# A change to a kernel

A Trainium2 kernel in raw Bass. Each change is traced through the code before it is run; then its result is given, and at the end why.

## The inputs

From the reference program:

~~~python
kernel_name = 'mk_gnn_preln_d2_gnn_r8_7b1fc5'
~~~

The reference program's inputs, by name, type and shape:

~~~text
x: float32 [6250, 96]
src: int32 [206250]
dst: int32 [206250]
edge_attr_96: float32 [206250, 96]
L0_gnn_W1: float32 [96, 192]
L0_gnn_b1: float32 [192]
L0_gnn_W2: float32 [192, 96]
L0_gnn_b2: float32 [96]
L0_gnn_eps: float32 [1]
L1_gnn_qW: float32 [96, 96]
L1_gnn_kW: float32 [96, 96]
L1_gnn_vW: float32 [96, 96]
~~~

## The kernel

This version passes the check below. Parts that the changes do not touch are left out, as marked.

~~~python
from contextlib import ExitStack
import numpy as np
import concourse.bass as bass
from concourse import mybir
from concourse.alu_op_type import AluOpType as ALU
F32 = mybir.dt.float32
F16 = mybir.dt.float16
BF16 = mybir.dt.bfloat16
I32 = mybir.dt.int32
ACT = mybir.ActivationFunctionType
AX = mybir.AxisListType
P = 128
N = 6250
D = 96
HID = 192
HEADS, DH = 4, 24
E = 206250
NT = -(-N // P)
NP = NT * P
TAIL = N - (NT - 1) * P
EP, EC = 110, 1875
G = 8
NG = NP // G
GPB = P // G
K = 3
WIN = K * P
QG = 32 // G
RING = 8
AHEAD = 4
CODE = G * NT
GP = 98
GQ = NG // GP
SC = 7
NS = NT // SC
CW = 448
NC_ = NP // CW
CT = CW // 4
LN_EPS = 1e-5
CLIP = 10.0
EXP_HI = float(np.exp(10.0))
EXP_LO = float(np.exp(-10.0))
GTILES = E // P
GREST = E - GTILES * P
PAIRS = [[(0, 0), (0, 1), (1, 0), (1, 1), (0, 2)], [(2, 0), (1, 2), (2, 1), (2, 2)]]
ROWS = [len(p) * DH for p in PAIRS]
def build(nc, x, src, dst, attr, W1, b1, W2, b2, eps, qW, kW, vW, out):
    ctx = ExitStack()
    with ctx:
        def dram(name, shape, dt):
            return nc.dram_tensor(name, shape, dt).ap()
# ... lines 51 to 58 left out
        qp_d = [dram(f"q{m}_d", [ROWS[m], HEADS, NP], BF16) for m in range(2)]
        kp_d = [dram(f"k{m}_d", [ROWS[m], HEADS, NP], BF16) for m in range(2)]
        v_d = dram("v_d", [NT, P, P], F32)
        flag_i = ctx.enter_context(nc.sbuf_tensor("flag_i", [1, 1], I32))
        start_i = ctx.enter_context(nc.sbuf_tensor("start_i", [1, NG], I32))
        ident = ctx.enter_context(nc.sbuf_tensor("ident", [P, P], F32))
        ones = ctx.enter_context(nc.sbuf_tensor("ones", [P, P], F32))
# ... lines 66 to 69 left out
def tools(nc, ctx):
    def sb(name, shape, dt):
        return ctx.enter_context(nc.sbuf_tensor(name, shape, dt))
    def ps(name, shape, dt=F32):
        return ctx.enter_context(nc.psum_tensor(name, shape, dt))
    def sem(name):
        return ctx.enter_context(nc.semaphore(name))
    return sb, ps, sem
# ... lines 78 to 87 left out
        sb, ps, sem = tools(nc, ctx)
# ... lines 89 to 106 left out
        cnt = sb("cnt", [GP, GQ], F32)
# ... lines 108 to 126 left out
        def _(sp):
            sp.dma_start(dstt[:], dst.rearrange("(p c) -> p c", c=EC)).then_inc(ids_in, 16)
            sp.dma_start(srct[:], src.rearrange("(p c) -> p c", c=EC)).then_inc(ids_in, 16)
            d2 = dst.rearrange("(p c) -> p c", c=EC)
            with nc.allow_non_contiguous_dma(reason="110 ids"):
                sp.dma_start(nexti[0:EP - 1, :], d2[1:EP, 0:1]).then_inc(small_in, 16)
            with nc.allow_non_contiguous_dma(reason="110 ids"):
                sp.dma_start(lasti[:, :], d2[:, EC - 1:EC].rearrange("p c -> c p")).then_inc(bnd_in, 16)
            sp.wait_ge(start_ready, 1)
            for q in range(GQ):
                with nc.allow_non_contiguous_dma(reason="98 numbers"):
                    sp.dma_start(start_d[0:1, q * GP:(q + 1) * GP].rearrange("a p -> p a"),
                                 start[:, q:q + 1]).then_inc(start_out, 16)
            sp.wait_ge(start_out, 16 * GQ)
            sp.dma_start(srow[:, 0:NG], start_d[:, 0:NG]).then_inc(srow_in, 16)
            sp.wait_ge(rec_ready, 1)
            sp.dma_start(rec_d.rearrange("(p c) k -> p c k", c=EC), rec[:, :, :]).then_inc(rec_out, 16)
            sp.wait_ge(rec_out, 16)
        @block.scalar
        def _(act):
            act.wait_ge(memset_done, 1)
            act.dma_start(xn[:, 0:NT - 1, :],
                          x[0:(NT - 1) * P, :].rearrange("(t p) f -> p t f", p=P)).then_inc(x_in, 16)
            act.dma_start(xn[0:TAIL, NT - 1, :], x[(NT - 1) * P:N, :]).then_inc(x_in, 16)
            act.wait_ge(x_in, 32)
            act.dma_start(xp_d.rearrange("(t p) f -> p t f", p=P), xn[:, :, :]).then_inc(x_out, 16)
            act.wait_ge(sqrt_in, 1)
            act.activation(rstd[:, :], rstd[:, :], ACT.Sqrt).then_inc(sqrt_out, 1)
            act.wait_ge(h_ready, 1)
            act.dma_start(h_d.rearrange("(t p) f -> p t f", p=P), xn[:, :, :]).then_inc(h_out, 16)
            act.wait_ge(h_out, 16)
        @block.gpsimd
        def _(pool):
            pool.memset(ident[:], 0.0).then_inc(pool_done, 1)
            pool.memset(ones[:], 1.0).then_inc(consts, 1)
            pool.iota(thr_i[:], pattern=[[GP * G, GQ]], base=0, channel_multiplier=G).then_inc(consts, 1)
            pool.wait_ge(pool_done, 1)
            pool.affine_select(out=ident[:], in_=ident[:], compare_op=ALU.not_equal, fill=1.0, base=0,
                               pattern=[[-1, P]], channel_multiplier=1).then_inc(consts, 1)
            pool.wait_ge(at_ready, 1)
            for q in range(GQ):
                pool.indirect_dma_start(
                    out=row[:, q, :], out_offset=None, in_=dst.rearrange("(p c) -> p c", c=EC),
                    in_offset=bass.IndirectOffsetOnAxis(ap=at_i[:, q:q + 1], axis=0),
                ).then_inc(rows_in, 16)
            pool.wait_ge(rows_in, 16 * GQ)
        @block.tensor
        def _(pe):
            pe.wait_ge(consts, 3)
            pe.wait_ge(lastf_ready, 1)
            pe.matmul(lastp[:, :], ones[0:1, 0:GP], lastf[:, :], start=True, stop=True).then_inc(lastp_ready, 1)
            pe.wait_ge(bad_ready, 1)
            pe.matmul(badp[:, 0:1], ones[0:EP, 0:1], bad[:, 0:1], start=True, stop=True).then_inc(badp_ready, 1)
# ... lines 180 to 241 left out
def edges(nc, src, dst, attr, h_d, aggr_d, rec_d, count_d, flag_i, start_i, ident, ones):
    count_rows = count_d[0:NP * NP, :].rearrange("(r c) o -> r (c o)", c=NP)
    ctx = ExitStack()
    with ctx:
        sb, ps, sem = tools(nc, ctx)
# ... lines 247 to 282 left out
        acc = ps("acc", [P, 2, 512])
# ... lines 284 to 297 left out
        SLICES = [range(13 * gi // GPB, 13 * (gi + 1) // GPB) for gi in range(GPB)]
        FIRST_SLICE = next(gi for gi in range(GPB) if SLICES[gi])
        def tiles_of(batch):
            return range(4 * batch, min(4 * batch + 4, NT))
# ... lines 302 to 321 left out
                def store(st, par):
                    rows = bass.ds(st * P if isinstance(st, int) else sp.snap(st * P), P)
                    sp.wait_ge(rows_ready, st + 1)
                    for piece in range(4):
                        cols = slice(piece * (NP // 4), (piece + 1) * (NP // 4))
                        sp.dma_start(count_rows[rows, cols], rowsT[:, par, cols]
                                     ).then_inc(rows_out[par], 16)
# ... lines 329 to 383 left out
                def store(st, par):
                    pool.wait_ge(rows_ready, st + 1)
                    pool.wait_ge(aggr_out, 16 * st)
                    pool.tensor_tensor(aggr[:, :], sums[:, par, 0, :], sums[:, par, 1, :], ALU.add).then_inc(sum_step, 1)
                    pool.wait_ge(sum_step, 2 * st + 1)
                    pool.tensor_tensor(aggr[:, :], aggr[:, :], sums[:, par, 2, :], ALU.add).then_inc(sum_step, 1)
                    pool.wait_ge(sum_step, 2 * st + 2)
                    pool.tensor_tensor(aggr[:, :], aggr[:, :], sums[:, par, 3, :], ALU.add).then_inc(summed, 1)
                    pool.wait_ge(summed, st + 3)
                    pool.dma_start(aggr_d[bass.ds(st * P, P), :], aggr[:, :]).then_inc(aggr_out, 16)
# ... lines 394 to 411 left out
                def add(t):
                    pool.wait_ge(g_idx_ready, 2 * t + 1)
                    pool.tensor_tensor(carrier[:, 1:2], carrier[:, 0:1], carrier[:, 0:1], ALU.add
                                       ).then_inc(g_carrier, 1)
                    pool.indirect_dma_start(out=g_h[:, :], out_offset=None, in_=h_d,
                                            in_offset=bass.IndirectOffsetOnAxis(ap=g_idx[:, 0:1], axis=0),
                                            ).then_inc(g_h_in, 16)
                    pool.wait_ge(g_idx_ready, 2 * t + 2)
                    pool.tensor_tensor(carrier[:, 2:3], carrier[:, 0:1], carrier[:, 0:1], ALU.add
                                       ).then_inc(g_carrier, 1)
                    pool.indirect_dma_start(out=aggr_d, out_offset=bass.IndirectOffsetOnAxis(ap=g_idx[:, 1:2], axis=0),
                                            in_=g_sum[:, :], in_offset=None, compute_op=ALU.add).then_inc(g_out, 16)
                    pool.indirect_dma_start(out=count_d, out_offset=bass.IndirectOffsetOnAxis(ap=g_idx[:, 2:3], axis=0),
                                            in_=g_cnt[:, :], in_offset=None, compute_op=ALU.add).then_inc(g_out, 16)
                    pool.wait_ge(g_carrier, 2 * t + 3)
                    pool.wait_ge(g_out, (t + 1) * 32)
# ... lines 428 to 517 left out
        def _(act):
            fast = act.value_load(flag_i[0:1, 0:1], min_val=0, max_val=1)
            with act.If(fast == 1):
                act.nop().then_inc(tp_used, 2)
                act.dma_start(hf[:, :, :], h_d.rearrange("(t p) f -> p t f", p=P)).then_inc(h_in, 16)
                def rows(st, par, batch):
                    tiles = tiles_of(batch)
                    n = st * 13 + batch
                    act.wait_ge(tp_ready, n + 1)
                    act.activation(rowsT[:, par, 4 * batch * P:(4 * batch + len(tiles)) * P],
                                   tp[:, batch % 2 if par == 0 else (batch + 1) % 2, 0:len(tiles) * P],
                                   ACT.Copy).then_inc(tp_used, 1)
                def finish(st, par):
                    act.wait_ge(tp_ready, (st + 1) * 13)
                    act.wait_ge(summed, st + 1)
                    act.activation(sums[:, par, :, :].rearrange("p a f -> p (a f)"), acc[:, par, 0:4 * D],
                                   ACT.Copy).then_inc(rows_ready, 1)
                def copies(b, par, has_stage):
                    for gi in range(GPB):
                        g = b * GPB + gi
                        act.wait_ge(grp_ready, g + 1)
                        act.activation(slab[:, par, :, gi * G:(gi + 1) * G].rearrange("p t d -> p d t"),
                                       grp[:, gi % 4, 0:CODE].rearrange("p (d t) -> p d t", t=NT),
                                       ACT.Copy).then_inc(slab_part, 1)
                        if has_stage:
                            if gi == 0:
                                act.wait_ge(rows_out[1 - par], 32 * (b - 1 - (1 - par)))
                            for batch in SLICES[gi]:
                                rows(b - 1, 1 - par, batch)
                    if has_stage:
                        finish(b - 1, 1 - par)
                def last(st):
                    act.wait_ge(rows_out[0], 64 * (st // 2))
                    for batch in range(13):
                        rows(st, 0, batch)
                    finish(st, 0)
                all_blocks(act, copies, last)
            with act.Else():
                act.nop()
        @block.tensor
        def _(pe):
            fast = pe.value_load(flag_i[0:1, 0:1], min_val=0, max_val=1)
            pe.wait_ge(set_done, 1)
            with pe.If(fast == 1):
                pe.nop().then_inc(group_done, RING)
                pe.wait_ge(consts, 1)
                def turn(st, par, batch):
                    n = st * 13 + batch
                    pe.wait_ge(tp_used, n + 1)
                    tiles = tiles_of(batch)
                    bank = batch % 2 if par == 0 else (batch + 1) % 2
                    for j, t in enumerate(tiles):
                        pe.matmul(acc[:, par, 0:3 * D], slab[:, par, t, :],
                                  hpart[:, t, :, :].rearrange("p a f -> p (a f)"),
                                  start=(t == 0), stop=(t == NT - 1), skip_group_check=True)
                        last = pe.matmul(tp[:, bank, j * P:(j + 1) * P], slab[:, par, t, :], ident16[:, :],
                                         start=True, stop=True)
                    last.then_inc(tp_ready, 1)
                def products(b, par, has_stage):
                    for gi in range(GPB):
                        g, slot, s = b * GPB + gi, gi % RING, gi % 2
                        pe.wait_ge(oh_ready, g + 1)
                        if gi >= 4 or has_stage:
                            pe.wait_ge(slab_part, g - 3)
                        for k in range(K):
                            last = pe.matmul(grp[:, gi % 4, 0:CODE], lane_oh[:, s, k, :], code_oh[:, s, k, :],
                                             start=(k == 0), stop=(k == K - 1))
                        last.then_inc(grp_ready, 1)
                        if gi == 0 and has_stage:
                            pe.wait_ge(rows_ready, b - 1)
                        pe.wait_ge(attr_in[slot], 16 * (GPB // RING * b + gi // RING + 1))
                        rows32 = slice(gi // QG * 32, gi // QG * 32 + 32)
                        for k in range(K):
                            last = pe.matmul(acc[rows32, par, 3 * D:4 * D], dst_oh[:, s, k, :], attr_w[:, slot, k, :],
                                             start=(gi % QG == 0 and k == 0), stop=(gi % QG == QG - 1 and k == K - 1),
                                             skip_group_check=True)
                        last.then_inc(group_done, 1)
                        if has_stage:
                            if gi == FIRST_SLICE:
                                pe.wait_ge(slab_part, b * GPB)
                            for batch in SLICES[gi]:
                                turn(b - 1, 1 - par, batch)
                def last_stage(st):
                    pe.wait_ge(slab_part, NG)
                    for batch in range(13):
                        turn(st, 0, batch)
                all_blocks(pe, products, last_stage)
            with pe.Else():
                def match(t):
                    pe.wait_ge(g_keys_in, t + 1)
                    for c in range(2):
                        last = pe.matmul(grp[:, 0, c * P:(c + 1) * P], g_keys[:, c, :], ident[:, :],
                                         start=True, stop=True)
                    last.then_inc(g_keysT, 1)
                    pe.wait_ge(g_m_ready, t + 1)
                    pe.matmul(acc[:, 0, 0:D], g_eq[:, 0, :], g_attr[:, :], start=True, stop=True).then_inc(g_summed, 1)
                with pe.Fori(0, GTILES) as t:
                    match(t)
                match(GTILES)
def nodes(nc, xp_d, W1, b1, W2, b2, eps, qW, kW, vW, h_d, aggr_d, xh_d, parts_d, kp_d, qp_d, v_d, ident, ones):
    ctx = ExitStack()
    W = SC * P
    with ctx:
        sb, ps, sem = tools(nc, ctx)
# ... lines 622 to 635 left out
        xh = sb("xh", [P, SC, D], F32)
# ... lines 637 to 652 left out
        NSP, NPOOL = 2, 2
        block = ctx.enter_context(nc.Block())
        halves = ((0, 4), (4, 3))
        def pack(eng, s, which):
            cols = bass.ds((s - 1) * W if isinstance(s, int) else eng.snap((s - 1) * W), W)
            eng.wait_ge(pool_out, 16 * NPOOL * s)
            for m in range(2):
                for slot, pair in enumerate(PAIRS[m]):
# ... lines 661 to 665 left out
        def _(sp):
            sp.dma_start(w1[:, :], W1).then_inc(w_in, 16)
            sp.dma_start(w2[:, :, :], W2.rearrange("(a p) n -> p a n", a=2)).then_inc(w_in, 16)
            with nc.allow_non_contiguous_dma(reason="192 numbers"):
                sp.dma_start(b1c[:, :], b1.rearrange("(a p) -> p a", a=2)).then_inc(w_in, 16)
            sp.dma_start(b2r[:, :], b2.rearrange("(a n) -> a n", a=1)).then_inc(w_in, 16)
            for n, w in enumerate((qW, kW, vW)):
                sp.dma_start(qkv[:, n, :], w).then_inc(w_in, 16)
            sp.dma_start(eps1[:, :], eps.rearrange("(a n) -> a n", a=1).to_broadcast([P, 1])).then_inc(w_in, 16)
            def load(s):
                rows = bass.ds(s * W if isinstance(s, int) else sp.snap(s * W), W)
                if not isinstance(s, int):
                    sp.wait_ge(x1_s, s)
                sp.dma_start(xt[:, :, :], xp_d[rows, :].rearrange("(t p) f -> p t f", p=P)).then_inc(in_s, 16)
                sp.dma_start(ht[:, :, :], h_d[rows, :].rearrange("(t p) f -> p t f", p=P)).then_inc(in_s, 16)
                sp.dma_start(at[:, :, :], aggr_d[rows, :].rearrange("(t p) f -> p t f", p=P)).then_inc(in_s, 16)
            load(0)
            with sp.Fori(1, NS) as s:
                load(s)
                pack(sp, s, 0)
            pack(sp, NS, 0)
            sp.wait_ge(packed[0], 16 * 9 * NS)
        @block.gpsimd
        def _(pool):
            pool.memset(vt[:, :, :, :], 0.0).then_inc(vt_set, 1)
            pool.wait_ge(vt_set, 1)
            pool.memset(vt[:, :, :, DH:DH + 1], 1.0).then_inc(vt_set, 1)
            def store(s):
                rows = bass.ds(s * W if isinstance(s, int) else pool.snap(s * W), W)
                pool.wait_ge(xh_s, s + 1)
                pool.dma_start(xh_d[rows, :].rearrange("(t p) f -> p t f", p=P), xh[:, :, :]).then_inc(sp_out, 16)
                pool.wait_ge(v_s, 2 * (s + 1))
                pool.dma_start(v_d[bass.ds(s * SC, SC), :, :].rearrange("t p c -> p t c"),
                               vt[:, :, :, :].rearrange("p t h c -> p t (h c)")).then_inc(sp_out, 16)
                for i in range(2):
                    pool.wait_ge(parts_s, 2 * s + i + 1)
                    pool.dma_start(parts_d[i, :, :, rows], parts[:, i, :, :]).then_inc(pool_out, 16)
            store(0)
            with pool.Fori(1, NS) as s:
                pack(pool, s, 1)
                store(s)
            pack(pool, NS, 1)
            pool.wait_ge(sp_out, 16 * NSP * NS)
            pool.wait_ge(packed[1], 16 * 9 * NS)
        @block.tensor
        def _(pe):
            pe.wait_ge(w_in, 128)
            with pe.Fori(0, NS) as s:
                pe.wait_ge(in_s, 48 * (s + 1))
                for c, (first, n) in enumerate(halves):
                    for j in range(n):
                        last = pe.transpose(pt[:, c, j * P:(j + 1) * P], at[:, first + j, :], ident[:, :])
                    last.then_inc(aT_p, 1)
                pe.wait_ge(parts_s, 2 * s)
                pe.wait_ge(aT_s, 2 * (s + 1))
                for a, bank in enumerate((pa, pb)):
                    for c in range(2):
                        pe.matmul(bank[:, c, 0:CW], w1[:, a * D:(a + 1) * D], aT[:, c * CW:(c + 1) * CW],
                                  start=True, stop=True).then_inc(hid_p, 1)
                pe.wait_ge(hid_s, 4 * (s + 1))
                pe.wait_ge(v_s, 2 * s)
                for c, (first, n) in enumerate(halves):
                    for j in range(n):
                        o, t = pm[:, c, j, 0:D], first + j
                        pe.matmul(o, ones[0:1, :], b2r[:, :], start=True, stop=False)
                        pe.matmul(o, hid[:, 0, t * P:(t + 1) * P], w2[:, 0, :], start=False, stop=False)
                        last = pe.matmul(o, hid[:, 1, t * P:(t + 1) * P], w2[:, 1, :], start=False, stop=True)
                    last.then_inc(mlp_p, 1)
                pe.wait_ge(h2_s, s + 1)
                for c, (first, n) in enumerate(halves):
                    for j in range(n):
                        last = pe.transpose(pt[:, c, j * P:(j + 1) * P], cen[:, first + j, :], ident[:, :])
                    last.then_inc(h2T_p, 1)
                pe.wait_ge(h2T_s, 2 * (s + 1))
                for n, (bank, done) in enumerate(((pa, q_p), (pb, k_p))):
                    for c in range(2):
                        last = pe.matmul(bank[:, c, 0:CW], qkv[:, n, :], h2T[:, c * CW:(c + 1) * CW],
                                         start=True, stop=True)
                    last.then_inc(done, 1)
                for c, (first, n) in enumerate(halves):
                    for j in range(n):
                        last = pe.matmul(pm[:, c, j, 0:D], h2T[:, (first + j) * P:(first + j + 1) * P],
                                         qkv[:, 2, :], start=True, stop=True)
                    last.then_inc(v_p, 1)
        @block.scalar
        def _(act):
            act.wait_ge(w_in, 128)
            act.wait_ge(vt_set, 2)
            with act.Fori(0, NS) as s:
                for c, (first, n) in enumerate(halves):
                    act.wait_ge(aT_p, 2 * s + c + 1)
                    act.activation(aT[:, first * P:(first + n) * P], pt[:, c, 0:n * P], ACT.Copy).then_inc(aT_s, 1)
                for a, bank in enumerate((pa, pb)):
                    for c in range(2):
                        act.wait_ge(hid_p, 4 * s + 2 * a + c + 1)
                        act.activation(hid[:, a, c * CW:(c + 1) * CW], bank[:, c, 0:CW], ACT.Relu,
                                       bias=b1c[:, a:a + 1]).then_inc(hid_s, 1)
                act.wait_ge(var_s, s + 1)
                act.activation(rstd[:, :], rstd[:, :], ACT.Sqrt).then_inc(std_s, 1)
                for c, (first, n) in enumerate(halves):
                    act.wait_ge(h2T_p, 2 * s + c + 1)
                    act.activation(h2T[:, first * P:(first + n) * P], pt[:, c, 0:n * P], ACT.Copy).then_inc(h2T_s, 1)
                act.wait_ge(sp_out, 16 * NSP * s)
                for c, (first, n) in enumerate(halves):
                    act.wait_ge(v_p, 2 * s + c + 1)
                    act.activation(vt[:, first:first + n, :, 0:DH],
                                   pm[:, c, 0:n, 0:D].rearrange("p t (h d) -> p t h d", h=HEADS),
                                   ACT.Copy).then_inc(v_s, 1)
        @block.vector
        def _(dve):
            dve.wait_ge(w_in, 128)
            dve.tensor_scalar(eps1[:, :], eps1[:, :], 1.0, None, ALU.add).then_inc(step_s, 1)
            dve.wait_ge(step_s, 1)
            with dve.Fori(0, NS) as s:
                STEPS = 17
# ... lines 781 to 798 left out
                step(dve.tensor_reduce(rstd[:, :], sq[:, :, :], axis=AX.X, op=ALU.add))
                dve.tensor_scalar(rstd[:, :], rstd[:, :], 1.0 / D, LN_EPS, ALU.mult, ALU.add).then_inc(var_s, 1)
                dve.wait_ge(std_s, s + 1)
                step(dve.reciprocal(rstd[:, :], rstd[:, :]))
                step(dve.tensor_tensor(cen[:, :, :], cen[:, :, :],
                                       rstd[:, :].unsqueeze(2).to_broadcast([P, SC, D]), ALU.mult))
                dve.tensor_scalar(cen[:, :, :], cen[:, :, :], 0.0, None, ALU.max).then_inc(h2_s, 1)
                dve.wait_ge(h2_s, s + 1)
                dve.wait_ge(sp_out, 16 * NSP * s)
                dve.wait_ge(pool_out, 16 * NPOOL * s)
                dve.tensor_tensor(xh[:, :, :], x1[:, :, :], cen[:, :, :], ALU.add).then_inc(xh_s, 1)
                for i, (bank, done) in enumerate(((pa, q_p), (pb, k_p))):
                    dve.wait_ge(done, s + 1)
                    p3 = parts[:, i, :, :].rearrange("p a (c n) -> p a c n", c=2)
                    l2 = left[:, :].rearrange("p (c n) -> p c n", c=2)
# ... lines 814 to 819 left out
def attention(nc, count_d, xh_d, kp_d, qp_d, v_d, ident, out):
    ctx = ExitStack()
    GJ = 7
    FIRST = [0] + [GJ + (GJ - 1) * k for k in range(8)]
    GROUPS = len(FIRST) - 1
    assert FIRST[-1] == NT
    R = 3
    CREDIT = R
    with ctx:
        sb, ps, sem = tools(nc, ctx)
        cnt = sb("counts", [P, 2, GJ, CW], F32)
        kb = [sb(f"kb{m}", [ROWS[m], 2, HEADS, GJ * P], BF16) for m in range(2)]
        vb = sb("vb", [P, 2, GJ, P], F32)
        qb = [sb(f"qb{m}", [ROWS[m], HEADS, CW], BF16) for m in range(2)]
        wa = sb("wa", [P, R + 1, 2, CW], F32)
        wb = sb("wb", [P, R + 1, 2, CW], F32)
        ten = sb("ten", [P, 1], F32)
        accs = sb("accs", [P, CW], F32)
        xh = sb("xh3", [CT, 4, D], F32)
        den = sb("den", [CT, 4, HEADS, 1], F32)
        res = sb("res", [CT, 4, HEADS, DH], F32)
        sc = ps("sc", [P, 3, 2, 512])
        acc = ps("acc3", [P, 512])
        tq = ps("tq", [CT, 4, P])
        q_in, xh_in = sem("q_in"), sem("xh_in")
        t_in = [sem("t_in0"), sem("t_in1")]
        sc_a, sc_b, clip_a, clip_b = sem("sc_a"), sem("sc_b"), sem("clip_a"), sem("clip_b")
        exp_a, exp_b, w_a, w_b, pv_done = sem("exp_a"), sem("exp_b"), sem("w_a"), sem("w_b"), sem("pv_done")
        ten_set, acc_out, tq_ready, den_s, o_ready, o_out = (sem(n) for n in (
            "ten_set", "acc_out", "tq_ready", "den_s", "o_ready", "o_out"))
        rows = count_d[0:NP * NP, :].rearrange("(r c) o -> r (c o)", c=NP)
        block = ctx.enter_context(nc.Block())
        def ring(t):
            return R if t == NT - 1 else t % R
        def vector_clips(t):
            return t % 3 == 2
        def place(t):
            k = max(k for k in range(GROUPS) if FIRST[k] <= t)
            return k, k % 2, t - FIRST[k]
        @block.sync
        def _(sp):
            def chunk(c):
                cols = bass.ds(c * CW if isinstance(c, int) else sp.snap(c * CW), CW)
                if not isinstance(c, int):
                    sp.wait_ge(sc_a, c * NT)
                    sp.wait_ge(sc_b, c * NT)
                for m in range(2):
                    sp.dma_start(qb[m][:, :, :], qp_d[m][:, :, cols]).then_inc(q_in, 16)
                for k in range(GROUPS):
                    first, n = FIRST[k], FIRST[k + 1] - FIRST[k]
                    if k >= 2:
                        sp.wait_ge(pv_done, c * NT + FIRST[k - 1] + CREDIT)
                    elif not isinstance(c, int):
                        sp.wait_ge(pv_done, (c - 1) * NT + FIRST[GROUPS + k - 1] + CREDIT)
                    s = k % 2
                    for m in range(2):
                        sp.dma_start(kb[m][:, s, :, 0:n * P], kp_d[m][:, :, first * P:(first + n) * P]
                                     ).then_inc(t_in[s], 16)
                    sp.dma_start(cnt[:, s, 0:n, :], rows[first * P:(first + n) * P, cols]
                                 .rearrange("(j p) s -> p j s", p=P)).then_inc(t_in[s], 16)
                    sp.dma_start(vb[:, s, 0:n, :], v_d[first:first + n, :, :].rearrange("j p c -> p j c")
                                 ).then_inc(t_in[s], 16)
                    if k == 2:
                        if not isinstance(c, int):
                            store(c - 1, CT)
                        sp.dma_start(xh[:, :, :], xh_d[cols, :].rearrange("(t p) f -> p t f", p=CT)
                                     ).then_inc(xh_in, 16)
            def store(c, last):
                sp.wait_ge(o_ready, c + 1)
                res3 = res[:, :, :, :].rearrange("p t h d -> p t (h d)")
                if last == CT:
                    sp.dma_start(out[bass.ds(c * CW, CW), :].rearrange("(t p) f -> p t f", p=CT),
                                 res3).then_inc(o_out, 16)
                    sp.wait_ge(o_out, 16 * (c + 1))
                else:
                    sp.dma_start(out[c * CW:c * CW + 3 * CT, :].rearrange("(t p) f -> p t f", p=CT),
                                 res3[:, 0:3, :]).then_inc(o_out, 16)
                    sp.dma_start(out[c * CW + 3 * CT:N, :], res3[0:last, 3, :]).then_inc(o_out, 16)
                    sp.wait_ge(o_out, 16 * (c + 2))
            chunk(0)
            with sp.Fori(1, NC_) as c:
                chunk(c)
            store(NC_ - 1, N - (NC_ - 1) * CW - 3 * CT)
        @block.tensor
        def _(pe):
            pe.nop().then_inc(pv_done, CREDIT)
            def scores(c, t):
                _, slot, j = place(t)
                for pair, done in ((0, sc_a), (1, sc_b)):
                    for h in range(2):
                        for m in range(2):
                            last = pe.matmul(sc[:, (2 * t + pair) % 3, h, 0:CW], kb[m][:, slot, 2 * pair + h, j * P:(j + 1) * P],
                                             qb[m][:, 2 * pair + h, :], start=(m == 0), stop=(m == 1))
                    last.then_inc(done, 1)
            def weigh(c, t):
                _, slot, j = place(t)
                for pair, w, ready in ((1, wb, w_b), (0, wa, w_a)):
                    pe.wait_ge(ready, c * NT + t + 1)
                    for h in range(2):
                        q = 2 * pair + h
                        last = pe.matmul(acc[32 * q:32 * q + 32, 0:CW], vb[:, slot, j, 32 * q:32 * q + 32],
                                         w[:, ring(t), h, :], start=(t == 0), stop=(t == NT - 1))
                last.then_inc(pv_done, 1)
            with pe.Fori(0, NC_) as c:
                pe.wait_ge(q_in, 32 * (c + 1))
                for t in range(NT + 1):
                    if t < NT:
                        k, slot, j = place(t)
                        if j == 0:
                            pe.wait_ge(t_in[slot], 64 * (GROUPS // 2) * c + 64 * (k // 2 + 1))
                        if t == 0:
                            pe.wait_ge(clip_a, c * NT)
                            pe.wait_ge(clip_b, c * NT)
                        else:
                            pe.wait_ge(clip_a, c * NT + t)
                            if t >= 2:
                                pe.wait_ge(clip_b, c * NT + t - 1)
                        scores(c, t)
                    if t == 2:
                        pe.wait_ge(acc_out, c)
                    if t >= 2:
                        weigh(c, t - 2)
                weigh(c, NT - 1)
                pe.wait_ge(acc_out, c + 1)
                pe.wait_ge(o_ready, c)
                for i in range(4):
                    last = pe.transpose(tq[:, i, :], accs[:, i * CT:(i + 1) * CT], ident[:, :])
                last.then_inc(tq_ready, 1)
        @block.scalar
        def _(act):
            act.wait_ge(ten_set, 1)
            with act.Fori(0, NC_) as c:
                for t in range(NT):
                    n, r = c * NT + t, ring(t)
                    if not vector_clips(t):
                        act.wait_ge(sc_b, n + 1)
                        act.wait_ge(pv_done, n - 2 + CREDIT)
                        act.activation(wb[:, r, :, :], sc[:, (2 * t + 1) % 3, :, 0:CW], ACT.Relu,
                                       bias=ten[:, 0:1], scale=-1.0).then_inc(clip_b, 1)
                        act.wait_ge(clip_b, n + 1)
                        act.activation(wb[:, r, :, :], wb[:, r, :, :], ACT.Exp,
                                       bias=ten[:, 0:1], scale=-1.0).then_inc(exp_b, 1)
                    else:
                        act.wait_ge(clip_b, n + 1)
                        act.activation(wb[:, r, :, :], wb[:, r, :, :], ACT.Exp).then_inc(exp_b, 1)
                    act.wait_ge(clip_a, n + 1)
                    act.activation(wa[:, r, :, :], wa[:, r, :, :], ACT.Exp).then_inc(exp_a, 1)
        @block.gpsimd
        def _(pool):
            pool.memset(ten[:, :], CLIP).then_inc(ten_set, 1)
            with pool.Fori(0, NC_) as c:
                for t in range(NT):
                    n, r = c * NT + t, ring(t)
                    k, slot, j = place(t)
                    if j == 0:
                        pool.wait_ge(t_in[slot], 64 * (GROUPS // 2) * c + 64 * (k // 2 + 1))
                    pool.wait_ge(exp_a, n + 1)
                    pool.tensor_tensor(wa[:, r, :, :], wa[:, r, :, :],
                                       cnt[:, slot, j, :].unsqueeze(1).to_broadcast([P, 2, CW]),
                                       ALU.mult).then_inc(w_a, 1)
        @block.vector
        def _(dve):
            with dve.Fori(0, NC_) as c:
                for t in range(NT):
                    n, r = c * NT + t, ring(t)
                    k, slot, j = place(t)
                    if j == 0:
                        dve.wait_ge(t_in[slot], 64 * (GROUPS // 2) * c + 64 * (k // 2 + 1))
                    dve.wait_ge(sc_a, n + 1)
                    dve.wait_ge(pv_done, n - 2 + CREDIT)
                    dve.tensor_scalar(wa[:, r, :, :], sc[:, (2 * t) % 3, :, 0:CW], CLIP, -CLIP,
                                      ALU.min, ALU.max).then_inc(clip_a, 1)
                    if vector_clips(t):
                        dve.wait_ge(sc_b, n + 1)
                        dve.tensor_scalar(wb[:, r, :, :], sc[:, (2 * t + 1) % 3, :, 0:CW], CLIP, -CLIP,
                                          ALU.min, ALU.max).then_inc(clip_b, 1)
                    dve.wait_ge(exp_b, n + 1)
                    dve.scalar_tensor_tensor(out=wb[:, r, :, :], in0=wb[:, r, :, :], scalar=EXP_LO,
                                             in1=cnt[:, slot, j, :].unsqueeze(1).to_broadcast([P, 2, CW]),
                                             op0=ALU.max, op1=ALU.mult).then_inc(w_b, 1)
                dve.wait_ge(pv_done, (c + 1) * NT + CREDIT)
                dve.wait_ge(tq_ready, c)
                dve.tensor_copy(accs[:, :], acc[:, 0:CW]).then_inc(acc_out, 1)
                dve.wait_ge(tq_ready, c + 1)
                num = tq[:, :, :].rearrange("p t (h d) -> p t h d", h=HEADS)
                dve.tensor_scalar(den[:, :, :, :], num[:, :, :, DH:DH + 1], 1e-8, None, ALU.add).then_inc(den_s, 1)
                dve.wait_ge(den_s, 3 * c + 1)
                dve.reciprocal(den[:, :, :, :], den[:, :, :, :]).then_inc(den_s, 1)
                dve.wait_ge(den_s, 3 * c + 2)
                dve.wait_ge(o_out, 16 * c)
                dve.tensor_tensor(res[:, :, :, :], num[:, :, :, 0:DH],
                                  den[:, :, :, :].to_broadcast([CT, 4, HEADS, DH]), ALU.mult).then_inc(den_s, 1)
                dve.wait_ge(den_s, 3 * c + 3)
                dve.wait_ge(xh_in, 16 * (c + 1))
                dve.tensor_tensor(res[:, :, :, :], res[:, :, :, :],
                                  xh[:, :, :].rearrange("p t (h d) -> p t h d", h=HEADS), ALU.add).then_inc(o_ready, 1)
_INS = ["x", "src", "dst", "edge_attr_96", "L0_gnn_W1", "L0_gnn_b1", "L0_gnn_W2", "L0_gnn_b2", "L0_gnn_eps",
        "L1_gnn_qW", "L1_gnn_kW", "L1_gnn_vW"]
def kernel(**inputs):
    import numpy as _np
    import concourse.bacc as _bacc
    from concourse import mybir as _mybir
    from concourse.bass_utils import run_bass_kernel_spmd as _run
    nc = _bacc.Bacc("TRN2", target_bir_lowering=False, num_devices=1)
    arrays, args = {}, []
    for name in _INS:
        a = _np.ascontiguousarray(inputs[name])
        arrays[f"in_{name}"] = a
        args.append(nc.dram_tensor(f"in_{name}", a.shape, _mybir.dt.from_np(a.dtype), kind="ExternalInput").ap())
    args.append(nc.dram_tensor("out_x", (N, D), _mybir.dt.float32, kind="ExternalOutput").ap())
    build(nc, *args)
    r = _run(nc, [arrays], core_ids=[0])
    return r.results[0]["out_x"]
~~~

## The check

Each version is built for the chip and then run in the instruction-level simulator with its race detector on. The run must end, and the outputs must be finite and agree with the reference within bounds. A version can fail by a data race, a semaphore race, a deadlock, NaN or inf, wrong values, a read of memory that it has not written, or a refusal by the build. The simulator fills memory that was never written with NaN and refuses most reads of bytes that still belong to an earlier tile. The race detector takes semaphore waits and drains, with what follows from them, as order. Queue order serves between TensorE's matmuls and transposes, except in the row-tile case below; on another engine it does not order a compute instruction's write after an earlier compute instruction's read, whatever the distance. It also counts as data races, when nothing orders them, two engines on one PSUM bank and 32-partition quadrant, reads included; two matmuls from different row tiles of one tiling mode into one bank and quadrant; and two Pool instructions in which different Q7 cores both read or both write the same 16 partitions, the cores being counted from each operand's start partition. A wait on an engine's compute instruction covers its earlier compute instructions. Most reads of SBUF or PSUM bytes last written under another tensor's name are refused, padding included.

## Change 1, to the kernel above

~~~diff
--- before.py
+++ after.py
@@ -823,24 +823,25 @@
     FIRST = [0] + [GJ + (GJ - 1) * k for k in range(8)]
     GROUPS = len(FIRST) - 1
     assert FIRST[-1] == NT
-    R = 3
+    LAG = 3
+    R = 7
+    assert NT % R == 0
     CREDIT = R
     with ctx:
         sb, ps, sem = tools(nc, ctx)
         cnt = sb("counts", [P, 2, GJ, CW], F32)
         kb = [sb(f"kb{m}", [ROWS[m], 2, HEADS, GJ * P], BF16) for m in range(2)]
         vb = sb("vb", [P, 2, GJ, P], F32)
-        qb = [sb(f"qb{m}", [ROWS[m], HEADS, CW], BF16) for m in range(2)]
-        wa = sb("wa", [P, R + 1, 2, CW], F32)
-        wb = sb("wb", [P, R + 1, 2, CW], F32)
+        qb = [sb(f"qb{m}", [ROWS[m], 2, HEADS, CW], BF16) for m in range(2)]
+        wa = sb("wa", [P, R, 2, CW], F32)
+        wb = sb("wb", [P, R, 2, CW], F32)
         ten = sb("ten", [P, 1], F32)
         accs = sb("accs", [P, CW], F32)
         xh = sb("xh3", [CT, 4, D], F32)
         den = sb("den", [CT, 4, HEADS, 1], F32)
         res = sb("res", [CT, 4, HEADS, DH], F32)
         sc = ps("sc", [P, 3, 2, 512])
-        acc = ps("acc3", [P, 512])
-        tq = ps("tq", [CT, 4, P])
+        acc = ps("acc3", [P, 2, 512])
         q_in, xh_in = sem("q_in"), sem("xh_in")
         t_in = [sem("t_in0"), sem("t_in1")]
         sc_a, sc_b, clip_a, clip_b = sem("sc_a"), sem("sc_b"), sem("clip_a"), sem("clip_b")
@@ -849,27 +850,34 @@
             "ten_set", "acc_out", "tq_ready", "den_s", "o_ready", "o_out"))
         rows = count_d[0:NP * NP, :].rearrange("(r c) o -> r (c o)", c=NP)
         block = ctx.enter_context(nc.Block())
-        def ring(t):
-            return R if t == NT - 1 else t % R
         def vector_clips(t):
             return t % 3 == 2
         def place(t):
             k = max(k for k in range(GROUPS) if FIRST[k] <= t)
             return k, k % 2, t - FIRST[k]
+        def loaded(c, t):
+            return 64 * (GROUPS // 2) * c + 64 * (place(t)[0] // 2 + 1)
+        def all_chunks(eng, chunk, end):
+            chunk(0, 0, False)
+            with eng.Fori(0, NC_ // 2 - 1) as i:
+                chunk(2 * i + 1, 1, True)
+                chunk(2 * i + 2, 0, True)
+            chunk(NC_ - 1, 1, True)
+            end(NC_ - 1, 1)
         @block.sync
         def _(sp):
-            def chunk(c):
+            def chunk(c, par, after):
                 cols = bass.ds(c * CW if isinstance(c, int) else sp.snap(c * CW), CW)
-                if not isinstance(c, int):
-                    sp.wait_ge(sc_a, c * NT)
-                    sp.wait_ge(sc_b, c * NT)
+                if after:
+                    sp.wait_ge(sc_a, (c - 1) * NT)
+                    sp.wait_ge(sc_b, (c - 1) * NT)
                 for m in range(2):
-                    sp.dma_start(qb[m][:, :, :], qp_d[m][:, :, cols]).then_inc(q_in, 16)
+                    sp.dma_start(qb[m][:, par, :, :], qp_d[m][:, :, cols]).then_inc(q_in, 16)
                 for k in range(GROUPS):
                     first, n = FIRST[k], FIRST[k + 1] - FIRST[k]
                     if k >= 2:
                         sp.wait_ge(pv_done, c * NT + FIRST[k - 1] + CREDIT)
-                    elif not isinstance(c, int):
+                    elif after:
                         sp.wait_ge(pv_done, (c - 1) * NT + FIRST[GROUPS + k - 1] + CREDIT)
                     s = k % 2
                     for m in range(2):
@@ -879,8 +887,8 @@
                                  .rearrange("(j p) s -> p j s", p=P)).then_inc(t_in[s], 16)
                     sp.dma_start(vb[:, s, 0:n, :], v_d[first:first + n, :, :].rearrange("j p c -> p j c")
                                  ).then_inc(t_in[s], 16)
-                    if k == 2:
-                        if not isinstance(c, int):
+                    if k == 3:
+                        if after:
                             store(c - 1, CT)
                         sp.dma_start(xh[:, :, :], xh_d[cols, :].rearrange("(t p) f -> p t f", p=CT)
                                      ).then_inc(xh_in, 16)
@@ -896,112 +904,121 @@
                                  res3[:, 0:3, :]).then_inc(o_out, 16)
                     sp.dma_start(out[c * CW + 3 * CT:N, :], res3[0:last, 3, :]).then_inc(o_out, 16)
                     sp.wait_ge(o_out, 16 * (c + 2))
-            chunk(0)
-            with sp.Fori(1, NC_) as c:
-                chunk(c)
-            store(NC_ - 1, N - (NC_ - 1) * CW - 3 * CT)
+            all_chunks(sp, chunk, lambda c, par: store(c, N - c * CW - 3 * CT))
         @block.tensor
         def _(pe):
             pe.nop().then_inc(pv_done, CREDIT)
-            def scores(c, t):
+            def scores(t, par, pair, done):
                 _, slot, j = place(t)
-                for pair, done in ((0, sc_a), (1, sc_b)):
-                    for h in range(2):
-                        for m in range(2):
-                            last = pe.matmul(sc[:, (2 * t + pair) % 3, h, 0:CW], kb[m][:, slot, 2 * pair + h, j * P:(j + 1) * P],
-                                             qb[m][:, 2 * pair + h, :], start=(m == 0), stop=(m == 1))
-                    last.then_inc(done, 1)
-            def weigh(c, t):
+                for h in range(2):
+                    for m in range(2):
+                        last = pe.matmul(sc[:, (2 * t + pair) % 3, h, 0:CW],
+                                         kb[m][:, slot, 2 * pair + h, j * P:(j + 1) * P],
+                                         qb[m][:, par, 2 * pair + h, :], start=(m == 0), stop=(m == 1))
+                last.then_inc(done, 1)
+            def weigh(c, par, t):
                 _, slot, j = place(t)
                 for pair, w, ready in ((1, wb, w_b), (0, wa, w_a)):
                     pe.wait_ge(ready, c * NT + t + 1)
                     for h in range(2):
                         q = 2 * pair + h
-                        last = pe.matmul(acc[32 * q:32 * q + 32, 0:CW], vb[:, slot, j, 32 * q:32 * q + 32],
-                                         w[:, ring(t), h, :], start=(t == 0), stop=(t == NT - 1))
+                        last = pe.matmul(acc[32 * q:32 * q + 32, par, 0:CW], vb[:, slot, j, 32 * q:32 * q + 32],
+                                         w[:, t % R, h, :], start=(t == 0), stop=(t == NT - 1))
                 last.then_inc(pv_done, 1)
-            with pe.Fori(0, NC_) as c:
+            def turn(c, par):
+                pe.wait_ge(acc_out, c + 1)
+                for i in range(4):
+                    last = pe.transpose(acc[0:CT, par, i * P:(i + 1) * P], accs[:, i * CT:(i + 1) * CT],
+                                        ident[:, :])
+                last.then_inc(tq_ready, 1)
+            def chunk(c, par, after):
                 pe.wait_ge(q_in, 32 * (c + 1))
-                for t in range(NT + 1):
-                    if t < NT:
-                        k, slot, j = place(t)
-                        if j == 0:
-                            pe.wait_ge(t_in[slot], 64 * (GROUPS // 2) * c + 64 * (k // 2 + 1))
-                        if t == 0:
-                            pe.wait_ge(clip_a, c * NT)
-                            pe.wait_ge(clip_b, c * NT)
-                        else:
-                            pe.wait_ge(clip_a, c * NT + t)
-                            if t >= 2:
-                                pe.wait_ge(clip_b, c * NT + t - 1)
-                        scores(c, t)
-                    if t == 2:
-                        pe.wait_ge(acc_out, c)
+                for t in range(NT):
+                    n = c * NT + t
+                    _, slot, j = place(t)
+                    if j == 0:
+                        pe.wait_ge(t_in[slot], loaded(c, t))
+                    if t == 0 and after:
+                        pe.wait_ge(clip_a, n)
                     if t >= 2:
-                        weigh(c, t - 2)
-                weigh(c, NT - 1)
-                pe.wait_ge(acc_out, c + 1)
-                pe.wait_ge(o_ready, c)
-                for i in range(4):
-                    last = pe.transpose(tq[:, i, :], accs[:, i * CT:(i + 1) * CT], ident[:, :])
-                last.then_inc(tq_ready, 1)
+                        pe.wait_ge(clip_b, n - 1)
+                    scores(t, par, 0, sc_a)
+                    if t == 0 and after:
+                        pe.wait_ge(clip_b, n)
+                    if t >= 1:
+                        pe.wait_ge(clip_a, n)
+                    scores(t, par, 1, sc_b)
+                    if t >= LAG:
+                        if t == LAG and after:
+                            pe.wait_ge(den_s, 3 * (c - 1))
+                        weigh(c, par, t - LAG)
+                    elif after:
+                        weigh(c - 1, 1 - par, NT - LAG + t)
+                    if t == LAG + 2 and after:
+                        turn(c - 1, 1 - par)
+            def end(c, par):
+                for t in range(NT - LAG, NT):
+                    weigh(c, par, t)
+                turn(c, par)
+            all_chunks(pe, chunk, end)
         @block.scalar
         def _(act):
             act.wait_ge(ten_set, 1)
-            with act.Fori(0, NC_) as c:
+            def chunk(c, par, after):
                 for t in range(NT):
-                    n, r = c * NT + t, ring(t)
+                    n, r = c * NT + t, t % R
                     if not vector_clips(t):
                         act.wait_ge(sc_b, n + 1)
-                        act.wait_ge(pv_done, n - 2 + CREDIT)
+                        act.wait_ge(pv_done, n - R + 1 + CREDIT)
                         act.activation(wb[:, r, :, :], sc[:, (2 * t + 1) % 3, :, 0:CW], ACT.Relu,
                                        bias=ten[:, 0:1], scale=-1.0).then_inc(clip_b, 1)
                         act.wait_ge(clip_b, n + 1)
                         act.activation(wb[:, r, :, :], wb[:, r, :, :], ACT.Exp,
                                        bias=ten[:, 0:1], scale=-1.0).then_inc(exp_b, 1)
-                    else:
+                    act.wait_ge(clip_a, n + 1)
+                    act.activation(wa[:, r, :, :], wa[:, r, :, :], ACT.Exp).then_inc(exp_a, 1)
+                    if vector_clips(t):
                         act.wait_ge(clip_b, n + 1)
                         act.activation(wb[:, r, :, :], wb[:, r, :, :], ACT.Exp).then_inc(exp_b, 1)
-                    act.wait_ge(clip_a, n + 1)
-                    act.activation(wa[:, r, :, :], wa[:, r, :, :], ACT.Exp).then_inc(exp_a, 1)
+            all_chunks(act, chunk, lambda c, par: None)
         @block.gpsimd
         def _(pool):
             pool.memset(ten[:, :], CLIP).then_inc(ten_set, 1)
-            with pool.Fori(0, NC_) as c:
+            def add(c):
+                pool.wait_ge(den_s, 3 * c + 3)
+                pool.wait_ge(xh_in, 16 * (c + 1))
+                pool.tensor_tensor(res[:, :, :, :], res[:, :, :, :],
+                                   xh[:, :, :].rearrange("p t (h d) -> p t h d", h=HEADS), ALU.add).then_inc(o_ready, 1)
+            def chunk(c, par, after):
                 for t in range(NT):
-                    n, r = c * NT + t, ring(t)
-                    k, slot, j = place(t)
+                    n, r = c * NT + t, t % R
+                    _, slot, j = place(t)
                     if j == 0:
-                        pool.wait_ge(t_in[slot], 64 * (GROUPS // 2) * c + 64 * (k // 2 + 1))
+                        pool.wait_ge(t_in[slot], loaded(c, t))
                     pool.wait_ge(exp_a, n + 1)
                     pool.tensor_tensor(wa[:, r, :, :], wa[:, r, :, :],
                                        cnt[:, slot, j, :].unsqueeze(1).to_broadcast([P, 2, CW]),
                                        ALU.mult).then_inc(w_a, 1)
+                    if t == LAG + 7 and after:
+                        add(c - 1)
+            all_chunks(pool, chunk, lambda c, par: add(c))
         @block.vector
         def _(dve):
-            with dve.Fori(0, NC_) as c:
-                for t in range(NT):
-                    n, r = c * NT + t, ring(t)
-                    k, slot, j = place(t)
-                    if j == 0:
-                        dve.wait_ge(t_in[slot], 64 * (GROUPS // 2) * c + 64 * (k // 2 + 1))
-                    dve.wait_ge(sc_a, n + 1)
-                    dve.wait_ge(pv_done, n - 2 + CREDIT)
-                    dve.tensor_scalar(wa[:, r, :, :], sc[:, (2 * t) % 3, :, 0:CW], CLIP, -CLIP,
-                                      ALU.min, ALU.max).then_inc(clip_a, 1)
-                    if vector_clips(t):
-                        dve.wait_ge(sc_b, n + 1)
-                        dve.tensor_scalar(wb[:, r, :, :], sc[:, (2 * t + 1) % 3, :, 0:CW], CLIP, -CLIP,
-                                          ALU.min, ALU.max).then_inc(clip_b, 1)
-                    dve.wait_ge(exp_b, n + 1)
-                    dve.scalar_tensor_tensor(out=wb[:, r, :, :], in0=wb[:, r, :, :], scalar=EXP_LO,
-                                             in1=cnt[:, slot, j, :].unsqueeze(1).to_broadcast([P, 2, CW]),
-                                             op0=ALU.max, op1=ALU.mult).then_inc(w_b, 1)
+            def weights(c, t):
+                _, slot, j = place(t)
+                if j == 0:
+                    dve.wait_ge(t_in[slot], loaded(c, t))
+                dve.wait_ge(exp_b, c * NT + t + 1)
+                dve.scalar_tensor_tensor(out=wb[:, t % R, :, :], in0=wb[:, t % R, :, :], scalar=EXP_LO,
+                                         in1=cnt[:, slot, j, :].unsqueeze(1).to_broadcast([P, 2, CW]),
+                                         op0=ALU.max, op1=ALU.mult).then_inc(w_b, 1)
+            def take(c, par):
                 dve.wait_ge(pv_done, (c + 1) * NT + CREDIT)
                 dve.wait_ge(tq_ready, c)
-                dve.tensor_copy(accs[:, :], acc[:, 0:CW]).then_inc(acc_out, 1)
+                dve.tensor_copy(accs[:, :], acc[:, par, 0:CW]).then_inc(acc_out, 1)
+            def divide(c, par):
                 dve.wait_ge(tq_ready, c + 1)
-                num = tq[:, :, :].rearrange("p t (h d) -> p t h d", h=HEADS)
+                num = acc[0:CT, par, :].rearrange("p (t h d) -> p t h d", t=4, h=HEADS)
                 dve.tensor_scalar(den[:, :, :, :], num[:, :, :, DH:DH + 1], 1e-8, None, ALU.add).then_inc(den_s, 1)
                 dve.wait_ge(den_s, 3 * c + 1)
                 dve.reciprocal(den[:, :, :, :], den[:, :, :, :]).then_inc(den_s, 1)
@@ -1009,10 +1026,30 @@
                 dve.wait_ge(o_out, 16 * c)
                 dve.tensor_tensor(res[:, :, :, :], num[:, :, :, 0:DH],
                                   den[:, :, :, :].to_broadcast([CT, 4, HEADS, DH]), ALU.mult).then_inc(den_s, 1)
-                dve.wait_ge(den_s, 3 * c + 3)
-                dve.wait_ge(xh_in, 16 * (c + 1))
-                dve.tensor_tensor(res[:, :, :, :], res[:, :, :, :],
-                                  xh[:, :, :].rearrange("p t (h d) -> p t h d", h=HEADS), ALU.add).then_inc(o_ready, 1)
+            def chunk(c, par, after):
+                for t in range(NT):
+                    n, r = c * NT + t, t % R
+                    dve.wait_ge(sc_a, n + 1)
+                    dve.wait_ge(pv_done, n - R + 1 + CREDIT)
+                    dve.tensor_scalar(wa[:, r, :, :], sc[:, (2 * t) % 3, :, 0:CW], CLIP, -CLIP,
+                                      ALU.min, ALU.max).then_inc(clip_a, 1)
+                    if vector_clips(t):
+                        dve.wait_ge(sc_b, n + 1)
+                        dve.tensor_scalar(wb[:, r, :, :], sc[:, (2 * t + 1) % 3, :, 0:CW], CLIP, -CLIP,
+                                          ALU.min, ALU.max).then_inc(clip_b, 1)
+                    if t >= 1:
+                        weights(c, t - 1)
+                    elif after:
+                        weights(c - 1, NT - 1)
+                    if after and t == LAG:
+                        take(c - 1, 1 - par)
+                    if after and t == LAG + 4:
+                        divide(c - 1, 1 - par)
+            def end(c, par):
+                weights(c, NT - 1)
+                take(c, par)
+                divide(c, par)
+            all_chunks(dve, chunk, end)
 _INS = ["x", "src", "dst", "edge_attr_96", "L0_gnn_W1", "L0_gnn_b1", "L0_gnn_W2", "L0_gnn_b2", "L0_gnn_eps",
         "L1_gnn_qW", "L1_gnn_kW", "L1_gnn_vW"]
 def kernel(**inputs):
~~~

### Trace

1. The diff, hunk by hunk.
 - Constants and buffers: LAG=3, R=7, CREDIT=7; `qb` gains a parity; `wa`/`wb` become 7 slots; `acc` has 2 banks; `tq` goes.
 - Helpers: `ring` goes; `loaded` and `all_chunks` appear.
 - SP: `qb` parity, sc waits one chunk older, store and xh at k==3.
 - PE: scores split per pair, weigh lags 3, tail carried into the next chunk, turn at t=5, new `den_s` wait.
 - ACT: pv_done wait by R; on vector tiles, exp of `wa` now comes first.
 - Pool: takes the residual add at t=10.
 - DVE: clips of tile t now precede weights of t-1; take at t=3; divide at t=7.

2. Space. PSUM: sc is 3*2*2 KiB = 6 banks and acc is 2, so 8 of 8. SBUF in this stage: cnt 25088, kb 28672, vb 7168, qb 14336, wa+wb 50176, accs 1792, xh 1536, res 1536, den 64, ten 4, giving 130372 bytes. The Trainium skill's SBUF page leaves about 208 KiB usable, so both fit.

3. `all_chunks`: chunk 0; then i=0..5 gives 1,2 up to 11,12; then 13 and end(13,1). All 14 chunks run and parity is c%2. NT%R = 49%7 = 0, so n%7 equals t%7 and the ring is continuous.

4. Could `qb[par]` be overwritten in use? Chunk c waits `sc_a` and `sc_b` at (c-1)*49, meaning chunk c-2 is fully scored. For `q_in`, the chunk c+1 loads follow pv_done waits inside chunk c, which PE reaches only after its own q_in wait. Both hold.

5. Group loads. FIRST = 0,7,13,19,25,31,37,43,49. k=0 of chunk c needs 43 tiles of c-1 weighed, which PE reaches at t=45. k=1 needs all 49, reached at t=2 of chunk c, and group 1 is first needed at t=7. The carried weigh of tiles 46..48 reads slot 1, and that slot is reloaded only after all 49. pv_done implies w_a and w_b, hence the count reads. The loads neither race nor block.

6. Score banks. Use u=2t+pair sits in slot u%3. Pair 0 of t needs the clip of pair 1 of t-2: `pe.wait_ge(clip_b, n - 1)`. Pair 1 needs pair 0 of t-1: `pe.wait_ge(clip_a, n)`. At a boundary u=96 is slot 0, u=97 slot 1, u=95 slot 2, covered by clip_a and clip_b at n. The counts are right provided each count of clip_b stands for the tiles in order; step 10 tests that.

7. acc banks. Chunk c writes bank par from t=3 after `den_s` 3*(c-1), the final read by divide(c-2). take(c-1) waits pv_done c*49+7, after weigh of tile 48. turn(c-1) waits acc_out c; divide waits tq_ready c. While DVE reads bank 1-par, PE writes bank par or waits. The four transposes fill 4*128 fp32 = one bank, output partitions 0..111. No bank is shared.

8. DVE lost its own `den_s` 3c+3 wait. Could the write of `den` in divide(c) pass the read in divide(c-1)? The tq_ready c+1 wait follows PE turn(c), whose acc_out wait is on take(c), a later DVE instruction than divide(c-1). A wait on an engine's compute instruction covers its earlier compute instructions, so this is ordered, divide(13) included. `accs` is guarded by tq_ready c.

9. Pool add. den_s 3c+3 covers the write of res; xh_in 16(c+1) covers xh. The next xh load follows o_ready. The next write of res waits o_out 16*c, which follows the store, which follows the add. Operands are all SBUF, legal for Pool. SP's final o_out is 13*16+32 = 240 = 16*15. Pool reaches t=10 with groups 0 and 1 only, so SP's block at k==3 ends.

10. Who increments `clip_b`, and in which order? ACT does for t%3 of 0 and 1, DVE for t%3 of 2. Waits by count need tile order. ACT's tile 3 follows DVE's tile 2, since ACT on tile 2 does `act.wait_ge(clip_b, n + 1)`. The other direction is DVE's tile 2 after ACT's tile 1. Before the change, DVE ran `dve.wait_ge(exp_b, n + 1)` of tile 1 before touching tile 2, and exp_b of tile 1 follows the Relu of tile 1. Now DVE at t=2 runs the clips first and `weights(c, t - 1)` after; the last exp_b wait before its clip_b is in weights(0) at t=1, requiring only exp_b 1.

11. Could another wait close it? For chunk 0, DVE at t=2 waits sc_a 3, pv_done 2-7+1+7 = 3 (met by the credit of 7), and sc_b 3. PE issues scores(2, pair 0) after clip_b >= 1, so tile 0 only, and pair 1 after clip_a >= 2, which is DVE's own. Neither mentions ACT's Relu of tile 1. ACT after exp_b of tile 0 still has the Exp of `wa` tile 0 before the Relu of tile 1. So DVE's increment for tile 2 and ACT's for tile 1 are unordered.

12. Consequence. With clip_b at 1 after tile 0, either increment can bring it to 2. ACT then does `act.wait_ge(clip_b, n + 1)` with n=1, wanting 2, between its Relu and the Exp on `wb[:,1]`. DVE's tile-2 increment can meet it while the Relu is unfinished. PE's t=3 wait is also clip_b >= 2, before rewriting slot 6%3=0, which held tile 1 pair 1 (u=3). DVE's increment can release it while ACT still reads those banks. The pattern recurs at t=5, 8, ..., 47 of every chunk.

13. Does the larger ring help at a middle trip? At n=51 the pv_done wait is 52, meaning 45 weighed tiles, far behind tile 50. No help.

14. Ring reuse: writing tile n waits for n-6 weighed tiles, so tile n-7 is consumed; sound. exp_b is incremented by ACT alone in tile order despite the swap, so weights reads the right tile.

15. Weighing: space, group loads, acc banks, den, res and xh are all closed by named waits. The one open fault is the shared `clip_b`, first met in chunk 0 at t=2, where two engines' increments are unordered and the waits for 2 can be met by either. It exists in the order graph on every schedule; the PSUM or wb data race is its possible consequence. The forecast is a semaphore race.

Verdict before the run: it fails with a semaphore race (chance of passing: 6 in 100).

### Result

The version failed with a semaphore race.

~~~text
SemaphoreRace: Activation (I-10064) waits for semaphore $205 clip_b >= 2, which can be met by Activation (I-10062) (incremented it to 2) and also by DVE (I-12145) (incremented it to 3): on hardware the wait may pass after either.
~~~

## Trying a fix

Step 10 found this fault: Activation's wait for `clip_b` >= 2 is tile 1's, I-10062 is likely its Relu, and I-12145 is DVE's tile-2 clip. A repair must order that clip behind tile 1's increment; waiting in DVE keeps the clips ahead of `weights`.

~~~diff
--- before.py
+++ after.py
@@ -1036,4 +1036,5 @@
                     if vector_clips(t):
                         dve.wait_ge(sc_b, n + 1)
+                        dve.wait_ge(clip_b, n)
                         dve.tensor_scalar(wb[:, r, :, :], sc[:, (2 * t + 1) % 3, :, 0:CW], CLIP, -CLIP,
                                           ALU.min, ALU.max).then_inc(clip_b, 1)
~~~

DVE's increment for tile n now follows the n increments of earlier tiles, and ACT's next one already waits for n + 1, so counts of `clip_b` follow tile order. The new wait cannot block: ACT's Relu of tile n - 1 needs scores, credit and clips that DVE and PE have already reached, and no `weights` of that tile. No space is added. What remains is a second fault that the first one hid; the bank, ring and store waits recount soundly. Chance of passing: 90 in 100.

The patched version passed the check.

The run confirms that DVE's wait for `clip_b` >= n closes the fault and blocks nothing, and it shows no second fault behind the first; the patched version was not run on a chip. It cures: counts follow tile order. It gives up the overlap of DVE's second clip with ACT's Relu of the tile before; `weights(c, t - 1)` waited for that tile's `exp_b` anyway. "A repair must order that clip" is too strong: separate semaphores with recounted waits would also serve.

## Why change 1 failed

Where the increments are equal, as `clip_b`'s are, a wait for a count names particular tiles only if every increment it does not count follows the wait or the increments it counted. Before the change, `dve.wait_ge(exp_b, n + 1)` of the preceding tile, placed ahead of DVE's next clip, supplied that order.

Results on a chip could be wrong (not run). Exp could read `wb` before the Relu landed. PE could rewrite a score slot while ACT still reads it, which the Trainium skill's PSUM page calls a collision with wrong data.

The trace in hindsight. The forecast of a semaphore race was right. Steps 10 to 12 decided it and hold: the order lost, the waits that do not restore it, and the wait that the message names. The result confirms the doubt on `clip_b` order left open in step 6. PE's wait at t=3 in step 12 is exposed by the same argument, though the message does not name it; the new DVE wait orders both.

To carry over. When a change reorders one engine's work around a wait, and a semaphore is incremented by two engines, check whether the moved wait was what kept their increments in count order. If it was, put that order back with a wait ahead of the increment, order the increment after every wait that does not count it, or give each producer its own semaphore and recount every wait, including ones that a later count used to cover.
